# A change to a kernel

A Trainium2 kernel in Tile for eight cores. Each change is traced through the code before it is run; then its result is given, and at the end why.

## The inputs

From the reference program:

~~~python
kernel_name = 'mk_adaln_d1_jaxref_r4_f7cf9a'
~~~

The reference program's inputs, by name, type and shape, before any split over the cores:

~~~text
L0_attn_x: bfloat16 [4, 1024, 512]
L0_attn_ln1_g: bfloat16 [512]
L0_attn_ln1_b: bfloat16 [512]
L0_attn_ln2_g: bfloat16 [512]
L0_attn_ln2_b: bfloat16 [512]
L0_attn_tm_w: bfloat16 [512]
L0_attn_tm_u: bfloat16 [512]
L0_attn_tm_mu_r: bfloat16 [512]
L0_attn_tm_mu_k: bfloat16 [512]
L0_attn_tm_mu_v: bfloat16 [512]
L0_attn_tm_Wr: bfloat16 [512, 512]
L0_attn_tm_Wk: bfloat16 [512, 512]
L0_attn_tm_Wv: bfloat16 [512, 512]
L0_attn_tm_Wout: bfloat16 [512, 512]
L0_attn_cm_mu_r: bfloat16 [512]
L0_attn_cm_mu_k: bfloat16 [512]
L0_attn_cm_Wr: bfloat16 [512, 512]
L0_attn_cm_Wk: bfloat16 [512, 512]
L0_attn_cm_Wv: bfloat16 [512, 512]
L0_ffn_Wr: bfloat16 [8, 512]
L0_ffn_Wg: bfloat16 [8, 352, 512]
L0_ffn_Wu: bfloat16 [8, 352, 512]
L0_ffn_Wd: bfloat16 [8, 512, 352]
L0_ffn_Wsg: bfloat16 [704, 512]
L0_ffn_Wsu: bfloat16 [704, 512]
L0_ffn_Wsd: bfloat16 [512, 704]
L0_c: bfloat16 [4, 512]
L0_wmod: bfloat16 [512, 3072]
~~~

## The kernel

This version passes the check below. Parts that the changes do not touch are left out, as marked.

~~~python
import concourse.bass as bass
import concourse.tile as tile
from concourse import mybir
from concourse.libnrt import PhysicalAddress
from concourse.replica_groups import get_dma_mask_from_physical, logical_to_physical_core_id
BF = mybir.dt.bfloat16
F16 = mybir.dt.float16
F32 = mybir.dt.float32
I32 = mybir.dt.int32
U16 = mybir.dt.uint16
ALU = mybir.AluOpType
ACTF = mybir.ActivationFunctionType
AXX = mybir.AxisListType.X
ET = mybir.EngineType
AX = ("core_a", "core_b", "hbm")
AB = ("core_a", "core_b")
EPS = 1e-5
# ... lines 18 to 31 left out
def kernel(tc, ins, outs):
# ... lines 33 to 36 left out
    V, S, G, PE, SP = nc.vector, nc.scalar, nc.gpsimd, nc.tensor, nc.sync
    import contextlib
    es = contextlib.ExitStack()
    with es:
        pool = lambda n, b=1: es.enter_context(tc.sbuf_pool(name=n, bufs=b))
        cp, wp, ap_, kp = pool("const"), pool("wts"), pool("act"), pool("work", 2)
        ps = es.enter_context(tc.psum_pool(name="ps", bufs=3))
        pt_cm = tc.psum_pool(name="pt", bufs=1)
        pt = pt_cm.__enter__()
        ep_cm = tc.sbuf_pool(name="early", bufs=1)
# ... lines 47 to 53 stand in the diff
            S.dma_start(out=nat1[:, i, :], in_=A(TW[i])[:, :])
        wm = big(1)[:, 0:4096].rearrange("p (k n) -> p k n", k=4)
        wmod = ins["L0_wmod"][:, :].rearrange("(k p) n -> p k n", p=128)
        S.dma_start(out=wm[:, :, 512:1024], in_=wmod[:, :, 512:1024])
        S.dma_start(out=wm[:, :, 0:512], in_=wmod[:, :, 0:512])
        vrowA = kp.tile([6, 512], BF, tag="r2", name="vrowA")
        vrowB = kp.tile([12, 512], BF, tag="t2", name="vrowB")
        cown = kp.tile([1, 512], BF, tag="z", name="cown")
        xhr = kp.tile([2, 512], BF, tag="z", name="xhr")
        call = kp.tile([4, 512], BF, tag="t2", name="call")
        pid = nc.sync.partition_id()
        SP.dma_start(out=cown[:], in_=ins["L0_c"][bass.ds(pid // 2, 1), :])
        x_sb = ap_.tile([128, 4, 512], BF, name="x_sb")
        xin = A("x")
        for g in range(2):
            SP.dma_start(out=x_sb[:, 2 * g:2 * g + 2, :],
                         in_=xin[0, bass.ds((pid % 2) * 512 + g * 256, 256), :].rearrange("(t p) d -> p t d", p=128))
        SP.dma_start(out=xhr[:], in_=xin[0, bass.ds((pid % 2) * 510, 2), :])
        vecA = ("ln1_g", "ln1_b", "tm_mu_r", "tm_mu_k", "tm_mu_v", "tm_u")
        vecB = ("ln2_g", "ln2_b", "cm_mu_r", "cm_mu_k")
        for i, v in enumerate(vecA):
            SP.dma_start(out=vrowA[i:i + 1, :], in_=A(v)[:].unsqueeze(0))
        for i in range(3, 7):
            SP.dma_start(out=nat1[:, i, :], in_=A(TW[i])[:, :])
        ns = ap_.tile([128, 2052], BF, tag="xa", name="ns")
# ... lines 79 to 87 left out
        natd = ap_.tile([128, 2052], BF, tag="h2T", name="natd")[:, 0:1408].rearrange("p (a n) -> p a n", a=4)
# ... lines 89 to 92 left out
        G.memset(zerob[:], 0.0)
        ident = cp.tile([128, 128], BF, name="ident")
        G.memset(ident[:], 0.0)
        G.affine_select(out=ident[:], in_=ident[:], compare_op=ALU.not_equal, fill=1.0, base=0,
                        pattern=[[-1, 128]], channel_multiplier=1)
        pw = mm()
        warmup = lambda n: [PE.matmul(pw[:, 0:128], zerob[:], zerob[:], start=True, stop=True) for _ in range(n)]
        warmup(30)
        mhalf = cp.tile([128, 8], F32, name="mhalf")
        G.memset(mhalf[:], -0.5)
        onesm = cp.tile([128, 128], F32, name="onesm")
        G.memset(onesm[:], 1.0 / 512)
        mtab = cp.tile([128, 8, 5], F32, name="mtab")
        G.memset(mtab[:], 0.0)
        G.memset(mtab[:, 1:8:2, 0:1], 1.0)
        for b in range(4):
            G.memset(mtab[:, 2 * b:2 * b + 2, 1 + b:2 + b], 1.0)
        masks = cp.tile([128, 5], F32, name="masks")
        SP.dma_start(out=masks[:], in_=mtab[:].rearrange("p a b -> p (a b)")[:, bass.ds(pid * 5, 5)])
        maskc = masks[:, 0:1]
        for i, v in enumerate(vecB):
            SP.dma_start(out=vrowB[i:i + 1, :], in_=A(v)[:].unsqueeze(0))
        SP.dma_start(out=vrowB[4:12, :], in_=Fw("Wr")[:, :])
        onesb = cp.tile([128, 128], BF, name="onesb")
        G.memset(onesb[:], 1.0)
        tri = cp.tile([128, 128], BF, name="tri")
        G.memset(tri[:], 1.0)
        G.affine_select(out=tri[:], in_=tri[:], compare_op=ALU.is_gt, fill=0.0, base=0,
                        pattern=[[1, 128]], channel_multiplier=-1)
        io = lambda t, pat, **kw: G.iota(t, pat, allow_small_or_imprecise_dtypes=True, **kw)
        iota8 = cp.tile([128, 8], F32, name="iota8")
        io(iota8[:], [[1, 8]], base=0, channel_multiplier=0)
        base128 = cp.tile([128, 8], F32, name="base128")
        io(base128[:].rearrange("p (a b) -> p a b", a=4), [[256, 4], [R, 2]], base=0, channel_multiplier=0)
        it16 = cp.tile([128, 8, 16], BF, name="it16")
        io(it16[:], [[0, 8], [1, 16]], base=0, channel_multiplier=0)
        it64 = cp.tile([128, 64], BF, name="it64")
        io(it64[:], [[1, 64]], base=0, channel_multiplier=0)
        val4 = cp.tile([128, 2], F32, name="val4")
        io(val4[:], [[512, 2]], base=0, channel_multiplier=4)
# ... lines 133 to 146 stand in the diff
        src4 = ep.tile([128, 2848], BF, name="src4")
        src5 = ep.tile([128, 1536], BF, name="src5")
        dst1 = wp.tile([128, 8, 768], BF, name="dst1")
        dst2 = wp.tile([128, 8, 1024], BF, name="dst2")
        dst3 = wp.tile([128, 8, 1096], BF, name="dst3")
        dst4 = wp.tile([128, 8, 2848], BF, name="dst4")
        dst5 = wp.tile([128, 8, 1536], BF, name="dst5")
        def src_1():
            p = tp()
            for i in range(3):
                for j in range(2):
                    PE.transpose(p[:, (i * 2 + j) * 128:(i * 2 + j + 1) * 128], nat1[:, i, j * 128:(j + 1) * 128], ident[:])
            S.copy(src1[:].rearrange("p a b -> p (a b)"), p[:, 0:768])
        def src_2():
            p = tp()
            for i in range(4):
                for j in range(2):
                    PE.transpose(p[:, (i * 2 + j) * 128:(i * 2 + j + 1) * 128], nat1[:, 3 + i, j * 128:(j + 1) * 128], ident[:])
            S.copy(src2[:], p[:])
        def src_3():
            p = tp()
            for i in range(2):
                for a in range(4):
                    PE.transpose(p[:, i * 352 + a * 88:i * 352 + (a + 1) * 88], natg[0:88, i, a, :], ident[0:88, 0:88])
            S.copy(src3[:, 0:704], p[:, 0:704])
            p = tp()
            for f, (f0, fn) in enumerate(FT):
                PE.transpose(p[0:fn, f * 128:(f + 1) * 128], natsd[:, f0:f0 + fn], ident[:])
            S.copy(src3[:, 704:960], p[:, 0:256])
            S.copy(src3[0:96, 960:1088], p[0:96, 256:384])
            p = mm()
            for ct in range(2):
                for k in range(4):
                    PE.matmul(p[:, ct * 4:ct * 4 + 4], wms[:, k, ct * 128:(ct + 1) * 128], sc[:, k, 0:4], start=(k == 0), stop=(k == 3))
            S.copy(src3[:, 1088:1096], p[:, 0:8])
        def src_4():
            for i in range(2):
                for k2_ in range(2):
                    p = tp()
                    for kk in range(2):
                        k = k2_ * 2 + kk
                        for a in range(4):
                            PE.transpose(p[:, kk * 352 + a * 88:kk * 352 + (a + 1) * 88], natm[:, i, a, k * 128:(k + 1) * 128], ident[0:88, 0:88])
                    S.copy(src4[:, i * 1408 + k2_ * 704:i * 1408 + (k2_ + 1) * 704], p[:, 0:704])
        def src_5():
            for f, (f0, fn) in enumerate(FT):
                p = tp()
                for dt in range(4):
                    PE.transpose(p[0:fn, dt * 128:(dt + 1) * 128], natd[:, dt, f0:f0 + fn], ident[:])
                S.copy(src5[0:fn, f * 512:(f + 1) * 512], p[0:fn, 0:512])
        G.memset(src3[96:128, 960:1088], 0.0)
        G.memset(src4[:, 2816:2848], 0.0)
        G.memset(src5[96:128, 1024:1536], 0.0)
        warm = cp.tile([128, 1], F32, name="warm")
        S.activation(warm[:], mhalf[:, 0:1], ACTF.Sigmoid)
        src_1()
        ccol = cp.tile([128, 4, 5], F32, name="ccol")
        vcA = cp.tile([128, 4, 6], F32, name="vcA")
# ... lines 205 to 214 stand in the diff
                PE.transpose(pv[:, 4 * k:4 * k + 4], call[:, k * 128:(k + 1) * 128], ident[0:4, 0:4])
            V.tensor_copy(ccol[:, :, 0:4], pv[:, 0:16].rearrange("p (k v) -> p k v", k=4))
            S.activation(sg[:, :, 0:4], ccol[:, :, 0:4], ACTF.Sigmoid)
            V.tensor_mul(sc[:, :, 0:4], sg[:, :, 0:4], ccol[:, :, 0:4])
        def vecs_a():
            pv = tp()
            for k in range(4):
                PE.transpose(pv[:, k * 6:k * 6 + 6], vrowA[:, k * 128:(k + 1) * 128], ident[0:6, 0:6])
            V.tensor_copy(vcA[:], pv[:, 0:24].rearrange("p (k v) -> p k v", k=4))
            V.tensor_scalar(ub[:], vcA[:, :, 5], 18.420680743952367, None, ALU.add)
        def halo_cols():
            pv = tp()
            for k in range(4):
                PE.transpose(pv[:, k * 2:k * 2 + 2], xhr[:, k * 128:(k + 1) * 128], ident[0:2, 0:2])
            V.tensor_copy(xhc[:], pv[:, 0:8].rearrange("p (k v) -> p k v", k=4))
        def vecs_b():
            pv = tp()
            for k in range(4):
                PE.transpose(pv[:, k * 12:k * 12 + 12], vrowB[:, k * 128:(k + 1) * 128], ident[0:12, 0:12])
            V.tensor_copy(vcB[:], pv[:, 0:48].rearrange("p (k v) -> p k v", k=4)[:, :, 0:4])
            V.tensor_copy(wrT[:], pv[:, 0:48].rearrange("p (k v) -> p k v", k=4)[:, :, 4:12])
        def vc(name, k):
            if name in vecA:
                i = vecA.index(name)
                return vcA[:, k, i:i + 1]
            i = vecB.index(name)
            return vcB[:, k, i:i + 1]
        ub = cp.tile([128, 4], F32, name="ub")
        def lhs1(w, ct, dt):
            o = w * 256 + (ct % 2) * 128
            return dst1[:, dt * 2 + ct // 2, o:o + 128]
        def lhs2(w, ct, dt):
            o = w * 256 + (ct % 2) * 128
            return dst2[:, dt * 2 + ct // 2, o:o + 128]
        def row2(w, ct):
            o = w * 256 + (ct % 2) * 128
            return dst2[:, ct // 2:8:2, o:o + 128]
        r4 = lambda p: p[:].rearrange("p (a b) -> p a b", a=4)
        cc_cm = tc.collective(replica_groups=GROUPS, shared_outs=[dst1[:], dst2[:], dst3[:], dst4[:], dst5[:]], sems=10)
        cc1 = cc_cm.__enter__()
        def gather(i, d, s_):
            sap = s_[:].rearrange("p a b -> p (a b)") if len(s_.shape) == 3 else s_[:]
            inc = cc1.remote_dma_broadcast_einops(d[:], sap, remote_sem=cc1.sems[i], repeat="R p f -> S p R f",
                                                  local_sem=cc1.sems[5 + i])
            cc1.wait_inc(cc1.sems[5 + i], G.remote_dma_broadcast_local_sem_inc, acquire_for_writing=[s_[:]])
# ... lines 260 to 270 stand in the diff
                PE.matmul(p[:], scb[:, k, :], src[:, k, :], start=(k == 0), stop=(k == 3))
            return p
        def mod_cols():
            pv = tp()
            for i, t in enumerate((s_bc, a_bc)):
                for k in range(4):
                    PE.transpose(pv[:, (i * 4 + k) * 2:(i * 4 + k) * 2 + 1], t[0:1, k * 128:(k + 1) * 128], ident[0:1, 0:1])
# ... lines 278 to 320 stand in the diff
        h_sb = ap_.tile([128, 4, 512], BF, tag="h_sb", name="h_sb")
        hT = ap_.tile([128, 4, 514], BF, tag="hT", name="hT")
        xa = ap_.tile([128, 2052], BF, tag="xa", name="xa")[:, 0:2048].rearrange("p (t d) -> p t d", t=4)
# ... lines 324 to 417 stand in the diff
            mr = cp.tile([128, 8, 2, 4], F32, name="mr")
            V.tensor_mul(mr[:], dst3[:, :, 1088:1096].rearrange("p r (t b) -> p r t b", t=2),
                         masks[:, 1:5].unsqueeze(1).unsqueeze(1).to_broadcast([128, 8, 2, 4]))
            mv_ = cp.tile([128, 16], F32, name="mvl")
            V.reduce_sum(mv_[:], mr[:].rearrange("p r t b -> p (r t) b"), axis=AXX)
            V.tensor_copy(mcol[:, 8:12], mv_[:, 4:8])
            V.tensor_scalar(mcol[:, 12:16], mv_[:, 8:12], 1.0, None, ALU.add)
            gs = cp.tile([128, 16], F32, name="gs")
            V.tensor_scalar(gs[:], mv_[:], 0.0, 2.0, ALU.is_ge, ALU.mult)
            V.tensor_scalar(gs[:], gs[:], -1.0, None, ALU.add)
# ... lines 428 to 430 left out
            V.tensor_copy(mcol[:, 16:20], mv_[:, 12:16])
            for dst, o in ((ga, 0), (gb, 12)):
                p = mm()
                for k in range(4):
                    dg = kp.tile([128, 128], BF, tag="dA", name="dg", bufs=4)
                    V.tensor_scalar(dg[:], ident[:], mv_[:, o + k:o + k + 1], None, ALU.mult)
# ... lines 437 to 479 stand in the diff
            p = mm()
            for u in range(2):
                for k in range(4):
                    PE.matmul(p[:, u * 8:u * 8 + 8], hm[:, u * 128:(u + 1) * 128, k], wrT[:, k, :], start=(k == 0), stop=(k == 3))
            lg = t_([128, 2, 8], F32, "lg")
            V.tensor_copy(lg[:], p[:, 0:16].rearrange("p (u e) -> p u e", u=2))
# ... lines 486 to 493 left out
            for c in range(2):
                V.tensor_tensor(M[:, c], iota8[:].unsqueeze(1).to_broadcast([128, 2, 8]),
                                ixf[:, :, c:c + 1].to_broadcast([128, 2, 8]), ALU.is_equal)
            Ms = t_([128, 2, 8], BF, "Ms")
            V.tensor_add(Ms[:], M[:, 0], M[:, 1])
            p = mm()
# ... lines 500 to 512 left out
            V.tensor_scalar(ov[:], posn[:, 0:16], R - 0.5, 4096.0, ALU.is_ge, ALU.mult)
            V.tensor_add(ov[:], ov[:], posn[:, 0:16])
            pb = t_([128, 2, 8], F32, "pb")
            V.tensor_add(pb[:], ov[:].rearrange("p (u e) -> p u e", u=2), base128[:].unsqueeze(1).to_broadcast([128, 2, 8]))
# ... lines 517 to 523 left out
            V.tensor_scalar(si[:, 1], si[:, 0], 15, None, ALU.bitwise_and)
            V.tensor_scalar(si[:, 2], si[:, 0], 4, None, ALU.arith_shift_right)
            sf = t_([128, 2, 4], F32, "sf")
            V.tensor_copy(sf[:], si[:, 1:3])
            p = mm()
            for c in range(2):
                for u in range(2):
                    j = c * 2 + u
                    a = kp.tile([128, 128], BF, tag="dA", name="dA", bufs=4)
                    V.tensor_scalar(a[:], it16[:].rearrange("p a b -> p (a b)"), sf[:, 0, j:j + 1], None, ALU.is_equal)
                    b = kp.tile([128, 64], BF, tag="dB", name="dB", bufs=4)
                    V.tensor_scalar(b[:], it64[:], sf[:, 1, j:j + 1], val4[:, u:u + 1], ALU.is_equal, ALU.mult)
                    PE.matmul(p[:, 0:64], a[:], b[:], start=(j == 0), stop=(j == 3))
            s4 = t_([128, 4], F32, "s4")
            V.tensor_scalar(s4[:], sl[:], 1023.0, 2.0, ALU.min, ALU.mult)
            rb = t_([128, 4, 8], F16, "rb")
            V.tensor_mul(rb[:], s4[:].unsqueeze(2).to_broadcast([128, 4, 8]), R8[:].unsqueeze(1).to_broadcast([128, 4, 8]))
            PE.matmul(p[:, 64:96], Qm[:], rb[:].rearrange("p a b -> p (a b)"), start=True, stop=True)
# ... lines 542 to 544 left out
            V.tensor_sub(d[:], m8[:], m8[:, :, 0:1].to_broadcast([128, 2, 8]))
            e1 = t_([128, 2, 8], F32, "e1")
            e2 = t_([128, 2, 8], F32, "e2")
            S.activation(e1[:], d[:], ACTF.Sigmoid)
            S.activation(e2[:], d[:], ACTF.Sigmoid, scale=-1.0)
# ... lines 550 to 555 left out
            V.tensor_mul(w[:], e1[:, :, 0:2], sm2[:].unsqueeze(2).to_broadcast([128, 2, 2]))
            return dict(M=M, w=w, cnt=cnt, cnti=cnti, idx=idx)
        def overflow(rr, fp):
# ... lines 559 to 562 left out
            flag = nc.values_load(mosti[0:1, 0:1], engines=[ET.PE, ET.Activation, ET.DVE], min_val=0, max_val=256,
# ... lines 564 to 567 left out
        def dense(g, r, fp, base):
# ... lines 569 to 574 left out
                acc = [kp.tile([128, 512], F32, tag="dl", name="acc") for u in range(2)]
                for u in range(2):
                    V.memset(acc[u][:], 0.0)
                for e in range(8):
# ... lines 579 to 588 left out
                    for u in range(2):
# ... lines 590 to 592 left out
                        V.scalar_tensor_tensor(acc[u][:], p[:], wf[:, u, e:e + 1], acc[u][:], ALU.mult, ALU.add)
# ... lines 594 to 597 left out
        def shared(g):
            hm = hms[g]
            gu = late.tile([128, 2, 3, 256], BF, tag="sgu", name=f"sgu{g}")
            for hh in range(2):
                for f, (f0, fn) in enumerate(FT):
                    pp = mm()
                    for j in range(2):
                        for k in range(4):
                            PE.matmul(pp[0:fn, j * 256:(j + 1) * 256], dst3[:, k * 2 + hh, j * 352 + f0:j * 352 + f0 + fn], hm[:, :, k], start=(k == 0), stop=(k == 3))
                    sl = late.tile([128, 256], BF, tag="sl", name="sl", bufs=2)
                    S.activation(sl[0:fn, :], pp[0:fn, 0:256], ACTF.Silu)
                    V.tensor_mul(gu[0:fn, hh, f, :], sl[0:fn, :], pp[0:fn, 256:512])
            for u in range(2):
                tt = g * 2 + u
                p = mm()
                for hh in range(2):
                    for f, (f0, fn) in enumerate(FT):
                        PE.matmul(r4(p), gu[0:fn, hh, f, u * 128:(u + 1) * 128], dst3[0:fn, hh:8:2, 704 + f * 128:704 + (f + 1) * 128],
                                  start=(hh == 0 and f == 0), stop=(hh == 1 and f == 2))
                t = kp.tile([128, 512], BF, tag="t2", name="t2")
                V.tensor_mul(t[:], p[:], gb[:])
                V.tensor_add(bases[:, tt, :], t[:], x1[:, tt, :])
        def sparse(g, r, banks):
            hm = hms[g]
            yt = big(g)
            y = yt[:, 0:4096].rearrange("p (j a n i) -> p j i a n", j=2, a=4, i=2)
            G.tensor_scalar(yt[:, 0:4096].rearrange("p (a n i) -> p a (n i)", a=8, i=2)[:, :, 4 * R:512],
                            r["cnt"][:, 0:8].unsqueeze(2).to_broadcast([128, 8, 512 - 4 * R]), 0.0, None, ALU.mult)
            for e in range(8):
                if e % 2 == 0:
                    hgp = late.tile([128, 2 * R, 4], BF, tag="hg", name="hg", bufs=2)
                    G.indirect_copy(hgp[:], hm[:], r["idx"][:, e * 8:e * 8 + 16], i_know_this_is_slow=True)
                hg = hgp[:, (e % 2) * R:(e % 2) * R + R, :]
                ye = y[:, :, :, e // 2, (e % 2) * R:(e % 2) * R + R]
                n = nc.values_load(r["cnti"][0:1, e:e + 1], engines=[ET.PE], min_val=1, max_val=R,
# ... lines 633 to 642 left out
                sl = late.tile([128, 3 * R], BF, tag="esl", name="esl", bufs=2)
                S.activation(sl[:], pg[:, 0:3 * R], ACTF.Silu)
                gu = late.tile([128, 3, R], BF, tag="egu", name="egu", bufs=2)
# ... lines 646 to 651 left out
                if e % 2 == 0:
                    V.tensor_mul(ye, py[:, 0:4 * R].rearrange("p (j i n) -> p j i n", j=2, i=2),
                                 mcol[:, 16:20].rearrange("p (j i) -> p j i", j=2).unsqueeze(3).to_broadcast([128, 2, 2, R]))
                else:
                    for dt in range(4):
                        S.activation(ye[:, dt // 2, dt % 2, :], py[:, dt * R:(dt + 1) * R], ACTF.Identity, scale=mcol[:, 16 + dt:17 + dt])
            return yt
        def picks(g, r, yt):
            ys = []
            for j in range(2):
                t = late.tile([128, 512, 2], BF, tag=f"ysel{j}", name="ysel")
                G.indirect_copy(t[:], yt[:, j * 2048:(j + 1) * 2048].rearrange("p (n i) -> p n i", i=2), r["idx"][:, 64:96], i_know_this_is_slow=True)
                ys.append(t)
            return ys
        def combine(g, r, ys):
            for u in range(2):
                tt = g * 2 + u
                pp = []
                for c in range(2):
                    p = mm()
                    o = (c * 2 + u) * 128
                    for k in range(4):
                        PE.matmul(p[:, k * 128:(k + 1) * 128], ys[k // 2][:, o:o + 128, k % 2], ident[:], start=True, stop=True)
                    pp.append(p)
                t = kp.tile([128, 512], F32, tag="dl", name="cmb")
# ... lines 677 to 716 stand in the diff
        pb = es.enter_context(tc.psum_pool(name="pb", bufs=1))
        banks = [pb.tile([128, 512], F32, name=f"bank{i}") for i in range(5)]
        for b in banks:
            PE.matmul(b[:], zerob[:], x_sb[:, 0, :], start=True, stop=True)
        of = out[:, :, :].rearrange("b t d -> (b t) d").rearrange("(r t p) d -> r t p d", r=8, t=4)
        shared(0)
# ... lines 723 to 726 left out
        with tc.collective(replica_groups=GROUPS, shared_outs=[land[:, :, :, :]], sems=4) as cc:
            def send(g):
                for arm in tc.SwitchCoreId([ET.Pool, ET.SP]):
                    rank = arm.logical % 8
                    dst = logical_to_physical_core_id(arm.logical - rank, arm.node_id_4)
                    pa = PhysicalAddress.from_phys(dst, node_id=arm.node_id_4)
                    if rank == 0:
                        if g == 0:
                            cc.wait_entry_barrier(synchronizes=[land[:, :, :, :]])
                        due = sum(get_dma_mask_from_physical(logical_to_physical_core_id(arm.logical + i, arm.node_id_4), dst).bit_count()
                                  for i in range(1, 8))
                        for tt in (2 * g, 2 * g + 1):
                            cc.wait_inc(cc.sems[tt], due, acquire=[land[:, tt, :, :]])
                            SP.dma_start(out=of[0, tt], in_=outT[tt])
                            SP.dma_start(out=of[1:8, tt], in_=land[1:8, tt, :, :])
                    else:
                        mask = get_dma_mask_from_physical(arm.pa.phys, dst)
                        for tt in (2 * g, 2 * g + 1):
                            cc.remote_dma(land[rank, tt, :, :], outT[tt], remote_sem=cc.sems[tt],
                                          pid=pa.pnc, routing_id=pa.rid, dma_engine_mask=mask)
# ... lines 747 to 753 left out
~~~

## The check

Each version is built for the chip and then run in the instruction-level simulator with its race detector on. The run must end, and the outputs must be finite and agree with the reference within bounds. A version can fail by a data race, a semaphore race, a deadlock, NaN or inf, wrong values, a read of memory that it has not written, or a refusal by the build. The simulator fills memory that was never written with NaN and refuses most reads of bytes that still belong to an earlier tile. Tile gives a tile its slot at its first write; tiles of one tag take their slots in the order in which the code first writes them, while other ready work may be reordered; a deadlock over slots is found when the kernel is built.

## Change 1, to the kernel above

~~~diff
--- before.py
+++ after.py
@@ -47,7 +47,10 @@
         ep = ep_cm.__enter__()
         mm = lambda: ps.tile([128, 512], F32, tag="mm", name="mm")
         ma = lambda: pt.tile([128, 512], F32, tag="ma", name="ma", bufs=2)
-        tp = lambda: pt.tile([128, 1024], BF, tag="tp", name="tp", bufs=3)
+        mb = lambda: pt.tile([128, 512], F32, tag="mb", name="mb", bufs=1)
+        tp = lambda: pt.tile([128, 1024], BF, tag="tp", name="tp", bufs=2)
+        man = contextlib.ExitStack()
+        man.enter_context(tc.manual_schedule(engines={ET.PE, ET.Activation, ET.DVE, ET.Pool}))
         big = lambda i: ap_.tile([128, 4112], BF, tag=f"big{i}", name=f"big{i}")
         nat1 = ep.tile([128, 7, 256], BF, name="nat1")
         for i in range(3):
@@ -133,14 +136,15 @@
         pidx = cp.tile([128, 1], I32, name="pidx")
         io(pidx[:], [[0, 1]], base=0, channel_multiplier=1)
         plo = cp.tile([128, 2], I32, name="plo")
-        V.tensor_scalar(plo[:, 0:1], pidx[:], 15, None, ALU.bitwise_and)
-        V.tensor_scalar(plo[:, 1:2], pidx[:], 4, None, ALU.arith_shift_right)
         plof = cp.tile([128, 2], F32, name="plof")
-        V.tensor_copy(plof[:], plo[:])
         Qm = cp.tile([128, 128], F16, name="Qm")
-        V.tensor_scalar(Qm[:], it16[:].rearrange("p a b -> p (a b)"), plof[:, 0:1], None, ALU.is_equal)
         R8 = cp.tile([128, 8], F32, name="R8")
-        V.tensor_scalar(R8[:], iota8[:], plof[:, 1:2], None, ALU.is_equal)
+        def consts_v():
+            V.tensor_scalar(plo[:, 0:1], pidx[:], 15, None, ALU.bitwise_and)
+            V.tensor_scalar(plo[:, 1:2], pidx[:], 4, None, ALU.arith_shift_right)
+            V.tensor_copy(plof[:], plo[:])
+            V.tensor_scalar(Qm[:], it16[:].rearrange("p a b -> p (a b)"), plof[:, 0:1], None, ALU.is_equal)
+            V.tensor_scalar(R8[:], iota8[:], plof[:, 1:2], None, ALU.is_equal)
         src1 = ep.tile([128, 3, 256], BF, name="src1")
         src2 = ep.tile([128, 1024], BF, name="src2")
         src3 = ep.tile([128, 1096], BF, name="src3")
@@ -205,10 +209,14 @@
         xhc = cp.tile([128, 4, 2], F32, name="xhc")
         vcB = cp.tile([128, 4, 4], F32, name="vcB")
         wrT = cp.tile([128, 4, 8], BF, name="wrT")
-        pv = tp()
-        for k in range(4):
-            PE.transpose(pv[:, 2 * k:2 * k + 1], cown[:, k * 128:(k + 1) * 128], ident[0:1, 0:1])
-        V.tensor_copy(ccol[:, :, 4], pv[:, 0:8:2])
+        def c_own():
+            pv = tp()
+            for k in range(4):
+                PE.transpose(pv[:, 2 * k:2 * k + 1], cown[:, k * 128:(k + 1) * 128], ident[0:1, 0:1])
+            V.tensor_copy(ccol[:, :, 4], pv[:, 0:8:2])
+            S.activation(sg[:, :, 4], ccol[:, :, 4], ACTF.Sigmoid)
+            V.tensor_mul(sc[:, :, 4], sg[:, :, 4], ccol[:, :, 4])
+            V.tensor_copy(scb[:], sc[:, :, 4:5].to_broadcast([128, 4, 128]))
         def c_all():
             pv = tp()
             for k in range(4):
@@ -260,11 +268,8 @@
             cc1.wait_inc(cc1.sems[i], inc, acquire=[d[:]])
         gather(0, dst1, src1)
         sg = cp.tile([128, 4, 5], F32, name="sg")
-        S.activation(sg[:, :, 4], ccol[:, :, 4], ACTF.Sigmoid)
         sc = cp.tile([128, 4, 5], BF, name="sc")
-        V.tensor_mul(sc[:, :, 4], sg[:, :, 4], ccol[:, :, 4])
         scb = cp.tile([128, 4, 128], BF, name="scb")
-        V.tensor_copy(scb[:], sc[:, :, 4:5].to_broadcast([128, 4, 128]))
         def mod_row(src):
             p = mm()
             for k in range(4):
@@ -278,43 +283,55 @@
             V.tensor_copy(mcol[:, 0:8], pv[:, 0:16:2])
         s_bc = ep.tile([128, 512], BF, name="s_bc")
         a_bc = ep.tile([128, 512], BF, name="a_bc")
-        def stats2(srcs, halo=None, n=0):
-            mv = kp.tile([128, 4, 2], F32, tag="mv", bufs=4, name="mv")
-            hmean = None
-            if halo is not None:
+        def newstat():
+            mv = kp.tile([128, 2, 2], F32, tag="mv", bufs=4, name="mv")
+            rs = kp.tile([128, 2], F32, tag="rs", bufs=4, name="rs")
+            return mv, rs
+        def bn(st_, u, src):
+            st = kp.tile([128, 6], F32, tag="st", bufs=6, name="st")
+            V.bn_stats(st[:], src)
+            V.bn_aggr(st_[0][:, u, :], st[:])
+        def powr(dst, src, n):
+            G.tensor_scalar(dst, src, EPS, None, ALU.add)
+            G.tensor_tensor(dst, dst, mhalf[:, 0:n], ALU.pow)
+        def rstd(st_):
+            powr(st_[1][:], st_[0][:, :, 1], 2)
+        def apply(st_, u, dst, src, eng):
+            mv, rs = st_
+            if eng == "S":
+                nm = kp.tile([128, 1], F32, tag="nm", bufs=4, name="nm")
+                V.scalar_tensor_tensor(nm[:], mv[:, u, 0:1], -1.0, rs[:, u:u + 1], ALU.mult, ALU.mult)
+                S.activation(dst, src, ACTF.Identity, bias=nm[:], scale=rs[:, u:u + 1])
+            else:
+                V.tensor_scalar(dst, src, mv[:, u, 0:1], rs[:, u:u + 1], ALU.subtract, ALU.mult)
+        class Halo:
+            def __init__(self, src, n):
+                self.src, self.n = src, n
+            def sums(self):
+                n = self.n
                 e = kp.tile([128, 4, 4], F32, tag="he", name="he")
-                V.tensor_copy(e[:, :, 0:n], halo)
+                V.tensor_copy(e[:, :, 0:n], self.src)
                 V.tensor_mul(e[:, :, n:2 * n], e[:, :, 0:n], e[:, :, 0:n])
-                p = mm()
+                self.p = mm()
                 for k in range(4):
-                    PE.matmul(p[:, 0:2 * n], onesm[:], e[:, k, 0:2 * n], start=(k == 0), stop=(k == 3))
-            for u in range(2):
-                st = kp.tile([128, 6], F32, tag="st", bufs=6, name="st")
-                V.bn_stats(st[:], srcs[u])
-                V.bn_aggr(mv[:, u, :], st[:])
-                if u == 0 and halo is not None:
-                    hmean = kp.tile([128, 4], F32, tag="hm_", name="hm_")
-                    V.tensor_copy(hmean[:, 0:2 * n], p[:, 0:2 * n])
-                    q = kp.tile([128, 2], F32, tag="hq", name="hq")
-                    V.tensor_mul(q[:, 0:n], hmean[:, 0:n], hmean[:, 0:n])
-                    V.tensor_sub(mv[:, 2:2 + n, 1], hmean[:, n:2 * n], q[:, 0:n])
-            rs = kp.tile([128, 4], F32, tag="rs", bufs=4, name="rs")
-            G.tensor_scalar(rs[:, 0:2 + n], mv[:, 0:2 + n, 1], EPS, None, ALU.add)
-            G.tensor_tensor(rs[:, 0:2 + n], rs[:, 0:2 + n], mhalf[:, 0:2 + n], ALU.pow)
-            return mv, rs, hmean
-        def apply2(dsts, srcs, mr_):
-            mv, rs = mr_[0:2]
-            nm = kp.tile([128, 1], F32, tag="nm", bufs=4, name="nm")
-            V.scalar_tensor_tensor(nm[:], mv[:, 1, 0:1], -1.0, rs[:, 1:2], ALU.mult, ALU.mult)
-            S.activation(dsts[1], srcs[1], ACTF.Identity, bias=nm[:], scale=rs[:, 1:2])
-            V.tensor_scalar(dsts[0], srcs[0], mv[:, 0, 0:1], rs[:, 0:1], ALU.subtract, ALU.mult)
-        def apply_halo(dst, src, n, mr_, sc_, of_):
-            rs, m = mr_[1:3]
-            z = kp.tile([128, 4, 2], F32, tag="hz", name="hz")
-            V.tensor_sub(z[:, :, 0:n], src, m[:, 0:n].unsqueeze(1).to_broadcast([128, 4, n]))
-            V.tensor_mul(z[:, :, 0:n], z[:, :, 0:n], rs[:, 2:2 + n].unsqueeze(1).to_broadcast([128, 4, n]))
-            V.tensor_mul(z[:, :, 0:n], z[:, :, 0:n], sc_.to_broadcast([128, 4, n]))
-            V.tensor_add(dst, z[:, :, 0:n], of_.to_broadcast([128, 4, n]))
+                    PE.matmul(self.p[:, 0:2 * n], onesm[:], e[:, k, 0:2 * n], start=(k == 0), stop=(k == 3))
+            def stat(self):
+                n = self.n
+                self.m = kp.tile([128, 4], F32, tag="hm_", name="hm_")
+                V.tensor_copy(self.m[:, 0:2 * n], self.p[:, 0:2 * n])
+                q = kp.tile([128, 2], F32, tag="hq", name="hq")
+                V.tensor_mul(q[:, 0:n], self.m[:, 0:n], self.m[:, 0:n])
+                V.tensor_sub(q[:, 0:n], self.m[:, n:2 * n], q[:, 0:n])
+                powr(q[:, 0:n], q[:, 0:n], n)
+                self.q = q
+                z = kp.tile([128, 4, 2], F32, tag="hz", name="hz")
+                V.tensor_sub(z[:, :, 0:n], self.src, self.m[:, 0:n].unsqueeze(1).to_broadcast([128, 4, n]))
+                self.z = z
+            def out(self, dst, sc_, of_):
+                n, z = self.n, self.z
+                V.tensor_mul(z[:, :, 0:n], z[:, :, 0:n], self.q[:, 0:n].unsqueeze(1).to_broadcast([128, 4, n]))
+                V.tensor_mul(z[:, :, 0:n], z[:, :, 0:n], sc_.to_broadcast([128, 4, n]))
+                V.tensor_add(dst, z[:, :, 0:n], of_.to_broadcast([128, 4, n]))
         def transposed(pz, z, u):
             for k in range(4):
                 PE.transpose(pz[:, k * 256 + u * 128:k * 256 + (u + 1) * 128], z[:, k * 128:(k + 1) * 128], ident[:])
@@ -324,94 +341,59 @@
         h2T = ap_.tile([128, 2052], BF, tag="h2T", name="h2T")[:].rearrange("p (k n) -> p k n", k=4)
         hraw = cp.tile([128, 4, 2], F32, name="hraw")
         zt2 = lambda: kp.tile([128, 2, 512], BF, tag="z", name="z", bufs=2)
-        def ln0(g):
-            z = h_sb[:, 2 * g:2 * g + 2, :]
-            srcs = [x_sb[:, g * 2 + u, :] for u in range(2)]
-            st = stats2(srcs, *((xhc[:], 2) if g == 0 else ()))
-            apply2([z[:, u, :] for u in range(2)], srcs, st)
-            return z, st
         zt = cp.tile([128, 4, 2], F32, name="zt")
-        def s1a(g, zs):
-            z, st0 = zs
-            pz = tp()
-            if g == 0:
-                apply_halo(hraw[:], xhc[:], 2, st0, mcol[:, 4:8].unsqueeze(2), mcol[:, 0:4].unsqueeze(2))
-            V.tensor_mul(z, z, a_bc[:].unsqueeze(1).to_broadcast([128, 2, 512]))
-            V.tensor_add(z, z, s_bc[:].unsqueeze(1).to_broadcast([128, 2, 512]))
-            z1 = zt2()
-            srcs = [h_sb[:, g * 2 + u, :] for u in range(2)]
-            st = stats2(srcs, *((hraw[:], 2) if g == 0 else ()))
-            apply2([z1[:, u, :] for u in range(2)], srcs, st)
-            if g == 0:
-                apply_halo(zt[:], hraw[:], 2, st, vcA[:, :, 0:1], vcA[:, :, 1:2])
-                V.tensor_scalar(hT[:, :, 0:2], zt[:], maskc, None, ALU.mult)
-            for u in range(2):
-                transposed(pz, z1[:, u], u)
+        xah = cp.tile([128, 4, 1], F32, name="xah")
+        zh = cp.tile([128, 4, 1], F32, name="zh")
+        hz_ = lambda g: h_sb[:, 2 * g:2 * g + 2, :]
+        def evac(dst, pz, sc_, of_):
             for k in range(4):
-                S.activation(hT[:, k, 2 + g * 256:258 + g * 256], pz[:, k * 256:(k + 1) * 256],
-                             ACTF.Identity, bias=vc("ln1_b", k), scale=vc("ln1_g", k))
+                S.activation(dst(k), pz[:, k * 256:(k + 1) * 256], ACTF.Identity, bias=of_(k), scale=sc_(k))
         def mixes(dsts, srcT, mus, lo, n, soff, ways):
             dl = kp.tile([128, 4, 258], BF, tag="dl", name="dl")
             cur = [srcT[:, k, lo + soff:lo + soff + n] for k in range(4)]
             prv = [srcT[:, k, lo + soff - 1:lo + soff - 1 + n] for k in range(4)]
-            for k in range(4):
-                V.tensor_sub(dl[:, k, 0:n], cur[k], prv[k])
-            for d, mu, way in zip(dsts, mus, ways):
-                for k in range(4):
-                    if way == "S":
-                        S.activation(d[:, k, lo:lo + n], dl[:, k, 0:n], ACTF.Identity, scale=vc(mu, k))
-            for d, mu, way in zip(dsts, mus, ways):
-                for k in range(4):
-                    if way == "S":
-                        V.tensor_add(d[:, k, lo:lo + n], d[:, k, lo:lo + n], prv[k])
-                    else:
-                        V.scalar_tensor_tensor(d[:, k, lo:lo + n], dl[:, k, 0:n], vc(mu, k), prv[k], ALU.mult, ALU.add)
-        def s1b(g):
+            def one(i, k):
+                d, mu, way = dsts[i], mus[i], ways[i]
+                if i == 0:
+                    V.tensor_sub(dl[:, k, 0:n], cur[k], prv[k])
+                if way == "S":
+                    S.activation(d[:, k, lo:lo + n], dl[:, k, 0:n], ACTF.Identity, scale=vc(mu, k))
+                    V.tensor_add(d[:, k, lo:lo + n], d[:, k, lo:lo + n], prv[k])
+                else:
+                    V.scalar_tensor_tensor(d[:, k, lo:lo + n], dl[:, k, 0:n], vc(mu, k), prv[k], ALU.mult, ALU.add)
+            return [[(lambda i=i, k=k: one(i, k)) for k in range(4)] for i in range(len(dsts))]
+        def run(l):
+            for f in l:
+                f()
+        def rkv(g, dt):
             lo, n = (0, 257) if g == 0 else (257, 256)
-            mixes((xk, xr, xv), hT, ("tm_mu_k", "tm_mu_r", "tm_mu_v"), lo, n, 1, "VSS")
-            for dt in range(4):
-                pr, pk, pv_ = mm(), mm(), ma()
-                for w, p, src in ((1, pk, xk), (0, pr, xr), (2, pv_, xv)):
-                    for ct in range(4):
-                        PE.matmul(p[:, 0:n], lhs1(w, ct, dt), src[:, ct, lo:lo + n], start=(ct == 0), stop=(ct == 3))
-                ks_ = kp.tile([128, 257], BF, tag="sk", name="sk")
-                S.activation(ks_[:, 0:n], pk[:, 0:n], ACTF.Sigmoid, bias=ub[:, dt:dt + 1])
-                rs_ = kp.tile([128, 257], BF, tag="sr", name="sr")
-                S.activation(rs_[:, 0:n], pr[:, 0:n], ACTF.Sigmoid)
-                vs_ = kp.tile([128, 257], BF, tag="sv", name="sv")
-                V.tensor_mul(vs_[:, 0:n], pv_[:, 0:n], ks_[:, 0:n])
-                V.tensor_mul(rw[:, dt, lo:lo + n], vs_[:, 0:n], rs_[:, 0:n])
-            if g == 0:
-                p = mm()
-                for dt in range(4):
-                    for ct in range(4):
-                        PE.matmul(p[:, dt:dt + 1], lhs2(0, ct, dt), rw[:, ct, 0:1], start=(ct == 0), stop=(ct == 3))
-                xah = cp.tile([128, 4, 1], F32, name="xah")
-                V.tensor_add(xah[:, :, 0], hraw[:, :, 1], p[:, 0:4])
-            pz = tp()
+            pr, pk, pv_ = mm(), mm(), mb()
+            for w, p, src in ((1, pk, xk), (0, pr, xr), (2, pv_, xv)):
+                for ct in range(4):
+                    PE.matmul(p[:, 0:n], lhs1(w, ct, dt), src[:, ct, lo:lo + n], start=(ct == 0), stop=(ct == 3))
+            ks_ = kp.tile([128, 257], BF, tag="sk", name="sk")
+            S.activation(ks_[:, 0:n], pk[:, 0:n], ACTF.Sigmoid, bias=ub[:, dt:dt + 1])
+            rs_ = kp.tile([128, 257], BF, tag="sr", name="sr")
+            S.activation(rs_[:, 0:n], pr[:, 0:n], ACTF.Sigmoid)
+            vs_ = kp.tile([128, 257], BF, tag="sv", name="sv")
+            V.tensor_mul(vs_[:, 0:n], pv_[:, 0:n], ks_[:, 0:n])
+            V.tensor_mul(rw[:, dt, lo:lo + n], vs_[:, 0:n], rs_[:, 0:n])
+        def wout(g):
             pp = []
             for u in range(2):
                 tt = g * 2 + u
                 p = ma()
+                PE.matmul(p[:], ident[:], h_sb[:, tt, :], start=True, stop=False)
                 for ct in range(4):
-                    PE.matmul(r4(p), rw[:, ct, 1 + tt * 128:129 + tt * 128], row2(0, ct), start=(ct == 0), stop=False)
-                PE.matmul(p[:], ident[:], h_sb[:, tt, :], start=False, stop=True)
+                    PE.matmul(r4(p), rw[:, ct, 1 + tt * 128:129 + tt * 128], row2(0, ct), start=False, stop=(ct == 3))
                 pp.append(p)
-            z1 = zt2()
-            srcs = [p[:] for p in pp]
-            st = stats2(srcs, *((xah[:], 1) if g == 0 else ()))
-            apply2([z1[:, u, :] for u in range(2)], srcs, st)
-            if g == 0:
-                zh = cp.tile([128, 4, 1], F32, name="zh")
-                apply_halo(zh[:], xah[:], 1, st, vcB[:, :, 0:1], vcB[:, :, 1:2])
-                V.tensor_scalar(h2T[:, :, 0:1], zh[:], maskc, None, ALU.mult)
-            for u in range(2):
-                S.copy(xa[:, g * 2 + u, :], pp[u][:])
-            for u in range(2):
-                transposed(pz, z1[:, u], u)
-            for k in range(4):
-                S.activation(h2T[:, k, 1 + g * 256:257 + g * 256], pz[:, k * 256:(k + 1) * 256],
-                             ACTF.Identity, bias=vc("ln2_b", k), scale=vc("ln2_g", k))
+            return pp
+        def wout_halo():
+            p = mm()
+            for dt in range(4):
+                for ct in range(4):
+                    PE.matmul(p[:, dt:dt + 1], lhs2(0, ct, dt), rw[:, ct, 0:1], start=(ct == 0), stop=(ct == 3))
+            V.tensor_add(xah[:, :, 0], hraw[:, :, 1], p[:, 0:4])
         ga = cp.tile([128, 512], BF, name="ga")
         gb = cp.tile([128, 512], BF, name="gb")
         def late_mod():
@@ -437,43 +419,33 @@
                     PE.matmul(p[:, k * 128:(k + 1) * 128], onesb[:], dg[:], start=True, stop=True)
                 S.copy(dst[:], p[:])
         k2 = ap_.tile([128, 4, 514], BF, tag="hT", name="k2")
-        def s2(g):
-            lo = g * 256
+        def s2_base(g):
             for tt in (2 * g, 2 * g + 1):
                 G.tensor_tensor(xa[:, tt, :], xa[:, tt, :], ga[:], ALU.mult)
                 G.tensor_tensor(xa[:, tt, :], xa[:, tt, :], x_sb[:, tt, :], ALU.add)
-            mixes((xk, xr), h2T, ("cm_mu_k", "cm_mu_r"), lo, 256, 1, "VS")
-            for dt in range(4):
-                p = mm()
-                for ct in range(4):
-                    PE.matmul(p[:, 0:256], lhs2(2, ct, dt), xk[:, ct, lo:lo + 256], start=(ct == 0), stop=(ct == 3))
-                rk = kp.tile([128, 256], BF, tag="rk", name="rk")
-                S.activation(rk[:], p[:, 0:256], ACTF.Relu)
-                V.tensor_mul(k2[:, dt, lo:lo + 256], rk[:], rk[:])
-            pz = tp()
-            for u in range(2):
-                tt = g * 2 + u
-                tk = slice(tt * 128, (tt + 1) * 128)
-                p = ma()
-                for ct in range(4):
-                    PE.matmul(r4(p), xr[:, ct, tk], row2(1, ct), start=(ct == 0), stop=(ct == 3))
-                r2 = kp.tile([128, 512], BF, tag="r2", name="r2")
-                S.activation(r2[:], p[:], ACTF.Sigmoid)
-                p = mm()
-                for ct in range(4):
-                    PE.matmul(r4(p), k2[:, ct, tk], row2(3, ct), start=(ct == 0), stop=(ct == 3))
-                V.tensor_mul(r2[:], r2[:], ga[:])
-                t = kp.tile([128, 512], BF, tag="t2", name="t2")
-                V.tensor_mul(t[:], p[:], r2[:])
-                V.tensor_add(x1[:, tt, :], t[:], xa[:, tt, :])
-            z1 = zt2()
-            srcs = [x1[:, g * 2 + u, :] for u in range(2)]
-            apply2([z1[:, u, :] for u in range(2)], srcs, stats2(srcs))
-            for u in range(2):
-                transposed(pz, z1[:, u], u)
-            for k in range(4):
-                S.activation(hms[g][:, :, k], pz[:, k * 256:(k + 1) * 256],
-                             ACTF.Identity, bias=mcol[:, 8 + k:9 + k], scale=mcol[:, 12 + k:13 + k])
+        def s2_k(g, dt):
+            lo = g * 256
+            p = mm()
+            for ct in range(4):
+                PE.matmul(p[:, 0:256], lhs2(2, ct, dt), xk[:, ct, lo:lo + 256], start=(ct == 0), stop=(ct == 3))
+            rk = kp.tile([128, 256], BF, tag="rk", name="rk")
+            S.activation(rk[:], p[:, 0:256], ACTF.Relu)
+            V.tensor_mul(k2[:, dt, lo:lo + 256], rk[:], rk[:])
+        def s2_r(tt):
+            p = ma()
+            for ct in range(4):
+                PE.matmul(r4(p), xr[:, ct, tt * 128:(tt + 1) * 128], row2(1, ct), start=(ct == 0), stop=(ct == 3))
+            r2 = kp.tile([128, 512], BF, tag="r2", name="r2")
+            S.activation(r2[:], p[:], ACTF.Sigmoid)
+            V.tensor_mul(r2[:], r2[:], ga[:])
+            return r2
+        def s2_v(tt, r2):
+            p = mm()
+            for ct in range(4):
+                PE.matmul(r4(p), k2[:, ct, tt * 128:(tt + 1) * 128], row2(3, ct), start=(ct == 0), stop=(ct == 3))
+            t = kp.tile([128, 512], BF, tag="t2", name="t2")
+            V.tensor_mul(t[:], p[:], r2[:])
+            V.tensor_add(x1[:, tt, :], t[:], xa[:, tt, :])
         def router(g):
             hm = hms[g]
             t_ = lambda shape, dt_, name: ap_.tile(shape, dt_, name=f"{name}{g}")
@@ -677,40 +649,182 @@
                 V.scalar_tensor_tensor(t[:], pp[0][:], r["w"][:, u, 0:1], bases[:, tt, :], ALU.mult, ALU.add)
                 V.scalar_tensor_tensor(outT[tt], pp[1][:], r["w"][:, u, 1:2], t[:], ALU.mult, ALU.add)
         mcol = cp.tile([128, 20], F32, name="mcol")
+        xrk = big(0)[:].rearrange("p (a k n) -> p a k n", a=2, k=4)
+        xr, xk = xrk[:, 0], xrk[:, 1]
+        xsrc = lambda g: [x_sb[:, g * 2 + u, :] for u in range(2)]
+        hsrc = lambda g: [h_sb[:, g * 2 + u, :] for u in range(2)]
+        c_own()
+        st0 = [newstat() for g in range(2)]
+        for u in range(2):
+            bn(st0[0], u, xsrc(0)[u])
+        rstd(st0[0])
+        pa = mod_row(wm[:, :, 512:1024])
+        for u in range(2):
+            bn(st0[1], u, xsrc(1)[u])
+        rstd(st0[1])
+        S.activation(a_bc[:], pa[:], ACTF.Identity, bias=1.0)
+        for g in range(2):
+            for u in range(2):
+                apply(st0[g], 1 - u, hsrc(g)[1 - u], xsrc(g)[1 - u], "SV"[u])
         halo_cols()
-        zz = [ln0(g) for g in range(2)]
-        S.activation(a_bc[:], mod_row(wm[:, :, 512:1024])[:], ACTF.Identity, bias=1.0)
-        S.copy(s_bc[:], mod_row(wm[:, :, 0:512])[:])
+        H0 = Halo(xhc[:], 2)
+        H0.sums()
+        psr = mod_row(wm[:, :, 0:512])
+        S.copy(s_bc[:], psr[:])
+        for g in range(2):
+            V.tensor_mul(hz_(g), hz_(g), a_bc[:].unsqueeze(1).to_broadcast([128, 2, 512]))
+        H0.stat()
         mod_cols()
+        V.tensor_add(hz_(0), hz_(0), s_bc[:].unsqueeze(1).to_broadcast([128, 2, 512]))
+        st1 = [newstat() for g in range(2)]
+        for u in range(2):
+            bn(st1[0], u, hsrc(0)[u])
+        rstd(st1[0])
+        H0.out(hraw[:], mcol[:, 4:8].unsqueeze(2), mcol[:, 0:4].unsqueeze(2))
+        H1 = Halo(hraw[:], 2)
+        H1.sums()
+        V.tensor_add(hz_(1), hz_(1), s_bc[:].unsqueeze(1).to_broadcast([128, 2, 512]))
+        bn(st1[1], 0, hsrc(1)[0])
+        z10 = zt2()
+        apply(st1[0], 1, z10[:, 1], hsrc(0)[1], "S")
+        apply(st1[0], 0, z10[:, 0], hsrc(0)[0], "V")
+        bn(st1[1], 1, hsrc(1)[1])
+        H1.stat()
+        rstd(st1[1])
         vecs_a()
-        s1a(0, zz[0])
+        pz0 = tp()
+        for u in range(2):
+            transposed(pz0, z10[:, u], u)
+        g1_ = lambda k: vc("ln1_g", k)
+        b1_ = lambda k: vc("ln1_b", k)
+        evac(lambda k: hT[:, k, 2:258], pz0, g1_, b1_)
+        H1.out(zt[:], vcA[:, :, 0:1], vcA[:, :, 1:2])
+        V.tensor_scalar(hT[:, :, 0:2], zt[:], maskc, None, ALU.mult)
         src_2()
         gather(1, dst2, src2)
-        s1a(1, zz[1])
+        z11 = zt2()
+        apply(st1[1], 0, z11[:, 0], hsrc(1)[0], "V")
+        apply(st1[1], 1, z11[:, 1], hsrc(1)[1], "V")
+        xvr = big(1)[:].rearrange("p (a k n) -> p a k n", a=2, k=4)
+        xv, rw = xvr[:, 0], xvr[:, 1]
+        M3 = ("tm_mu_k", "tm_mu_r", "tm_mu_v")
+        m0 = mixes((xk, xr, xv), hT, M3, 0, 257, 1, "VVS")
+        run(m0[0])
+        pz1 = tp()
+        for u in range(2):
+            transposed(pz1, z11[:, u], u)
+        run(m0[1])
+        evac(lambda k: hT[:, k, 258:514], pz1, g1_, b1_)
+        run(m0[2])
+        m1 = mixes((xk, xr, xv), hT, M3, 257, 256, 1, "VSS")
+        rkv(0, 0)
+        run(m1[0][0:2])
+        rkv(0, 1)
+        run(m1[0][2:4])
+        rkv(0, 2)
         c_all()
         src_3()
         gather(2, dst3, src3)
-        xrk = big(0)[:].rearrange("p (a k n) -> p a k n", a=2, k=4)
-        xvr = big(1)[:].rearrange("p (a k n) -> p a k n", a=2, k=4)
-        xr, xk, xv, rw = xrk[:, 0], xrk[:, 1], xvr[:, 0], xvr[:, 1]
+        run(m1[1])
+        rkv(0, 3)
+        run(m1[2])
+        rkv(1, 0)
+        vecs_b()
         src_4()
         gather(3, dst4, src4)
+        wout_halo()
+        H2 = Halo(xah[:], 1)
+        H2.sums()
+        pp0 = wout(0)
         src_5()
         gather(4, dst5, src5)
-        vecs_b()
-        s1b(0)
-        s1b(1)
+        rkv(1, 1)
+        st2 = [newstat() for g in range(2)]
+        for u in range(2):
+            bn(st2[0], u, pp0[u][:])
+        H2.stat()
+        rstd(st2[0])
+        rkv(1, 2)
+        z20 = zt2()
+        apply(st2[0], 1, z20[:, 1], pp0[1][:], "S")
+        apply(st2[0], 0, z20[:, 0], pp0[0][:], "V")
+        for u in range(2):
+            S.copy(xa[:, u, :], pp0[u][:])
+        H2.out(zh[:], vcB[:, :, 0:1], vcB[:, :, 1:2])
+        V.tensor_scalar(h2T[:, :, 0:1], zh[:], maskc, None, ALU.mult)
+        pz0 = tp()
+        for u in range(2):
+            transposed(pz0, z20[:, u], u)
+        g2_ = lambda k: vc("ln2_g", k)
+        b2_ = lambda k: vc("ln2_b", k)
+        evac(lambda k: h2T[:, k, 1:257], pz0, g2_, b2_)
+        rkv(1, 3)
+        N2 = ("cm_mu_k", "cm_mu_r")
+        n0 = mixes((xk, xr), h2T, N2, 0, 256, 1, "VS")
+        run(n0[0])
+        pp1 = wout(1)
+        for u in range(2):
+            bn(st2[1], u, pp1[u][:])
+        rstd(st2[1])
+        run(n0[1])
+        z21 = zt2()
+        apply(st2[1], 1, z21[:, 1], pp1[1][:], "S")
+        apply(st2[1], 0, z21[:, 0], pp1[0][:], "V")
+        for u in range(2):
+            S.copy(xa[:, 2 + u, :], pp1[u][:])
+        for dt in range(4):
+            s2_k(0, dt)
         ep_cm.__exit__(None, None, None)
         late = es.enter_context(tc.sbuf_pool(name="late", bufs=1))
+        pz1 = tp()
+        for u in range(2):
+            transposed(pz1, z21[:, u], u)
+        evac(lambda k: h2T[:, k, 257:513], pz1, g2_, b2_)
         late_mod()
         x1 = late.tile([128, 4, 512], BF, name="x1")
         hms = [late.tile([128, 256, 4], BF, name=f"hm{g}") for g in range(2)]
         land = nc.dram_tensor("land", [8, 4, 128, 512], BF)
         bases = ap_.tile([128, 4, 512], BF, tag="h_sb", name="bases")
-        s2(0)
+        s2_base(0)
+        r20 = [s2_r(tt) for tt in (0, 1)]
+        n1 = mixes((xk, xr), h2T, N2, 256, 256, 1, "VS")
+        run(n1[0])
+        for tt in (0, 1):
+            s2_v(tt, r20[tt])
+        st3 = [newstat() for g in range(2)]
+        for u in range(2):
+            bn(st3[0], u, x1[:, u, :])
+        rstd(st3[0])
+        s2_base(1)
+        run(n1[1])
+        for dt in range(4):
+            s2_k(1, dt)
+        z30 = zt2()
+        apply(st3[0], 1, z30[:, 1], x1[:, 1, :], "S")
+        apply(st3[0], 0, z30[:, 0], x1[:, 0, :], "V")
+        pz0 = tp()
+        for u in range(2):
+            transposed(pz0, z30[:, u], u)
+        c3 = lambda k: mcol[:, 12 + k:13 + k]
+        b3 = lambda k: mcol[:, 8 + k:9 + k]
+        evac(lambda k: hms[0][:, :, k], pz0, c3, b3)
+        r21 = [s2_r(tt) for tt in (2, 3)]
+        for tt in (2, 3):
+            s2_v(tt, r21[tt - 2])
+        for u in range(2):
+            bn(st3[1], u, x1[:, 2 + u, :])
+        rstd(st3[1])
+        consts_v()
         r0 = router(0)
-        s2(1)
+        z31 = zt2()
+        apply(st3[1], 1, z31[:, 1], x1[:, 3, :], "S")
+        apply(st3[1], 0, z31[:, 0], x1[:, 2, :], "V")
+        pz1 = tp()
+        for u in range(2):
+            transposed(pz1, z31[:, u], u)
+        evac(lambda k: hms[1][:, :, k], pz1, c3, b3)
         r1 = router(1)
+        man.close()
         outA = ap_.tile([128, 2052], BF, tag="xa", name="outA")
         outT = [outA[:, t * 512:(t + 1) * 512] for t in range(4)]
         pt_cm.__exit__(None, None, None)
~~~

### Trace

1. Hunks in order.
 - PSUM tags: `mb` is new with one buffer and `tp` drops from 3 to 2. `manual_schedule` covers PE, Activation, DVE and Pool until `man.close()`.
 - The constants `plo`, `plof`, `Qm`, `R8` move into `consts_v`.
 - `c_own` collects the own-row transposes and the `sg`, `sc`, `scb` writes.
 - `stats2`/`apply2`/`apply_halo` become `newstat`, `bn`, `rstd`, `apply` and `Halo` (tags `mv`, `rs`, `st`, `nm`, `he`, `hm_`, `hq`, `hz`).
 - `s1a`/`s1b` become `evac`, `mixes` (closures), `rkv`, `wout`, `wout_halo`.
 - `s2` becomes `s2_base`, `s2_k`, `s2_r`, `s2_v`.
 - The main sequence is interleaved by hand over `xa`, `h2T`, `hT`, `big0`, `big1`.

2. PSUM banks. `ps` has 3 `mm`; `pt` has `ma` 2, `mb` 1, `tp` 2. The total is 8 banks of 2 KiB, and a `tp` tile of 1024 bf16 is also 2 KiB. The PSUM page gives 8 banks, so the space closes.

3. With four engines in written order, and no `If` or loop among them, a slot deadlock needs a first write that does not stand, in the code, behind the last access of the tile that must leave. `tp`: `c_own`, `halo_cols`, `mod_cols` and `vecs_a` each finish with their V copy inside the function. `pz0` is transposed and then evacuated. `pz1` spans only `run(m0[1])`, which takes no `tp`. Never more than one is open across another request, so two suffice.

4. `mm`: does any span hold four? `pa` is open until `a_bc`, with only `bn` between. `H0.p` and `psr` make two. Near `H2`: the `wout_halo` tile is read by `V.tensor_add(xah...)` at once; `H2.p` stays open over `rkv(1, 1)`, which takes `pk` and `pr`. That is three, and `H2.stat()` comes before `rkv(1, 2)`. With rotation, `pk` takes the third bank and `pr` the one of `wout_halo`, whose reader is already earlier on DVE. The count fits exactly.

5. `ma`: `pp0` takes both banks and remains until `S.copy(xa[:, u, :], pp0[u][:])`. The intervening `rkv(1,1)` and `rkv(1,2)` use `mb`, not `ma`; that is what the new tag is for. `pp1` begins after those copies, and `s2_r` begins after the `pp1` copies. `mb` is released by `V.tensor_mul(vs_...)` in each `rkv`, before the next one's matmuls.

6. SBUF work tags. `z` has 2: `cown` and `xhr` are finished in `c_own` and `halo_cols`, before `z10` and `z11`. `z20` follows the transposes of `z10`, `z21` those of `z11`, `z30` and `z31` likewise. `r2`: `vrowA` is done at `vecs_a`; `r20` holds two until both `s2_v`, and `r21` is written after them. `t2`: `call` and `vrowB` end at `c_all` and `vecs_b`, long before `s2_v`. `dl`: `m0` and `m1` hold two; `n0` first writes after `run(m0[2])` and `run(m1[2])`; `n1` writes later. The stat tags `mv` and `rs` hold 4 with two pairs open. None of these cycles.

7. Reused tags in `ap_`. `xa` holds `ns` first; the new `xa` is first written by the `S.copy` after `src_5`, past `src_3` and `src_4`. `h2T` holds `natd`, read by `src_5`; the first new write is `V.tensor_scalar(h2T[:, :, 0:1]...)` after `src_5`. `k2` in tag `hT` is first written by `s2_k(0, 0)`, after `run(m1[2])`, the last reader of `hT`. `bases` follows `wout(1)`. `big1` holds `wm`, whose last reader is `psr`; `xv` is written at `m0[2]`.

8. `big0`: `xk` is now written by `run(m0[0])`, before `src_3` and `src_4`. Could a staged input such as `natm`, read only by `src_4`, live in that slot? If so, DVE would wait for PE transposes that stand behind `rkv`, which waits for `xk`: a cycle. The definition of `natm` is in the left-out lines. No printed line places anything in `big(0)` before `xrk`, so this remains an open risk and not a finding.

9. Names and definitions. `c_own` uses `sg`, `sc`, `scb`, defined before `c_own()` is called. `xr`, `xk` are bound at the start of the sequence, `xv`, `rw` before `m0`. `x1` and `hms` are bound before `s2_v` and the last `evac`; `late` opens after the last use of `a_bc`, `s_bc` and the `src` tiles. `consts_v()` runs before `router(0)`, the first reader of `Qm` and `R8`.

10. Index check. `m0`: lo 0, n 257, `cur` is hT[1:258], `prv` is hT[0:257]; columns 0:2 are written by `maskc` scaling and 2:258 by `evac`. `m1`: `cur` 258:514 and `prv` 257:513, the second `evac` having written 258:514. `wout(0)` reads rw 1:257, all from `rkv(0, *)`; `wout(1)` reads 257:513, after `rkv(1, 3)`. `n0` overwrites xk 0:256 after every `rkv`; `n1` reads h2T 256:513 and writes 256:512. `r20` reads xr 0:256 after `n0[1]`; `s2_k(1, *)` and `r21` follow `n1`.

11. `wout` accumulation: the identity matmul with `start=True` now covers the whole bank, and four `r4(p)` matmuls add, the last with `stop=(ct == 3)`. By the PSUM page of the Trainium skill, the first clears the bank's bits over its quadrants and overwrites, and the others add. The sum has the same terms as before.

12. Halo arithmetic: `q` becomes E[x²] − mean², then `powr` adds `EPS` and takes the power with `mhalf[:, 0:n]`. `z` is src minus mean, later times `q`, scale and offset, the old formula. The in-place write on Pool is elementwise over SBUF. GpSimd never receives a PSUM operand: `powr` reads `mv` or `q`, and `s2_base` reads `xa`, `ga`, `x_sb`.

13. Pool order: each `gather` waits on Pool, with later `rstd` behind it. The sources of `gather(1)` to `gather(4)` come from PE and Activation work written earlier, and each core sends before it waits, so no core's send needs another's later one. `vecs_b` precedes `H2.out`, which needs `vcB`, and precedes `router`, which needs `wrT`.

14. Weighing: slots, indices, order and values all close on the printed lines. The riskiest new access is the early write of `xk` into `big0`; `xrk = big(0)[:]` is its first printed tenant, and the left-out staging lines are the residual danger, which would appear as a slot deadlock at build. The next tightest, `pp0` held across `rkv`, is closed by `pr, pk, pv_ = mm(), mm(), mb()`. The forecast is a pass.

Verdict before the run: it passes the check (chance of passing: 66 in 100).

### Result

The version passed the check.

## Why change 1 passed

A near version deadlocked:

~~~text
concourse.bass_interp.DeadlockException: Deadlock detected!
Tile h2T_278 (needed by I-829, InstTensorScalarPtr from kernel.py::752) is waiting for a slot of tag 'h2T' (without tag= or offset=, a tile's tag is its name) of pool 'act' (bufs=1); all of that tag's slots are held by natd_154.
If the tiles on a line above must be live at the same time, raise bufs= for their tag or give some of them another tag.
Core 0, ins I-840, InstActivation from kernel.py::350 deadlocked waiting for instruction I-839, InstActivation from kernel.py::350 to start in instruction I-840
[cut]
~~~

From that version to this one:

~~~diff
--- before.py
+++ after.py
@@ -737,4 +737,6 @@
         H2.sums()
         pp0 = wout(0)
+        src_5()
+        gather(4, dst5, src5)
         rkv(1, 1)
         st2 = [newstat() for g in range(2)]
@@ -762,6 +764,4 @@
         run(n0[0])
         pp1 = wout(1)
-        src_5()
-        gather(4, dst5, src5)
         for u in range(2):
             bn(st2[1], u, pp1[u][:])
~~~

The narrow place is the one-slot tag `h2T` of pool `act`. `natd` holds it first, and `src_5` reads `natd` with PE transposes. The next tenant is `h2T`, first written by `V.tensor_scalar(h2T[:, :, 0:1], zh[:], maskc, None, ALU.mult)`. The rule comes from the check's text and the message: Tile gives a slot at first write, and that write waits until the old tile's readers are done. Under `tc.manual_schedule` the four engines keep the written order.

In this version `src_5()` stands right after `pp0 = wout(0)`, before that write. PE reaches the transposes without needing `h2T`, so the slot comes free.

The near version put `src_5()` and its gather after `pp1 = wout(1)`. DVE stops at the `h2T` write (I-829, `InstTensorScalarPtr`; by the hunk's numbering, kernel.py line 752 is this line). `V.tensor_mul(rw[...])` of `rkv(1, 3)` stands behind it on DVE. `wout(1)` reads that `rw` on PE, ahead of the `natd` transposes. Each waits for the other. The message names `h2T_278` waiting and `natd_154` holding. I-840, an activation stuck behind I-839, comes like it from line 350, the `S.activation` of `evac`, which here also writes `h2T`. Only those two lines differ between the versions. No chip run exists.

The trace in hindsight. The forecast was right. Step 7 decided it: `h2T` holds `natd`, and its first new write comes after `src_5`. It did not follow the cycle that the other order makes.

Step 13, "each `gather` waits on Pool, with later `rstd` behind it", is false if it means a wait for the arrivals. The printed `cc1.wait_inc` calls pass no `block_collective=True`, so they execute nothing and hold no engine; later accesses to the buffers in `acquire=` wait, and so do later writes for `acquire_for_writing=`.

Step 4 is false in "with only `bn` between": `rstd(st0[1])` also stands there, and it takes no `mm`.

Step 8 was a guess about `natm` in left-out lines; the pass settles that no such slot deadlock arises. Step 7's reading of `ns` also rested on left-out lines. Step 14 ranked `big0` above the `h2T` slot that broke the near version.

To carry over. When code is hand-ordered under a manual schedule and a one-slot tag is passed from a staging tile to a later tile, check that the staging tile's last reader stands before the new tile's first write and needs nothing queued behind that write.
